# A change to a kernel

A Trainium2 kernel in raw Bass. Each change is traced through the code before it is run; then its result is given, and at the end why.

## The inputs

From the reference program:

~~~python
kernel_name = 'mk_decoder_preln_d1_seqx_r4_586e8d'
~~~

The reference program's inputs, by name, type and shape:

~~~text
x: float32 [4, 512, 256]
ctx_1024: float32 [4, 512, 256]
mask_BxS2_bk1: bool [4, 512]
L0_attn_W_Q: float32 [16, 64, 256]
L0_attn_W_K: float32 [16, 64, 256]
L0_attn_W_V: float32 [16, 64, 256]
L0_attn_W_O: float32 [16, 256, 64]
L0_xattn_Wq: float32 [256, 256]
L0_xattn_bq: float32 [256]
L0_xattn_Wk: float32 [256, 256]
L0_xattn_bk: float32 [256]
L0_xattn_Wv: float32 [256, 256]
L0_xattn_bv: float32 [256]
L0_xattn_Wo: float32 [256, 256]
L0_xattn_bo: float32 [256]
L0_ffn_wqkv: float32 [2, 256, 1536]
L0_ffn_q_scale: float32 [2, 64]
L0_ffn_k_scale: float32 [2, 64]
L0_ffn_wo: float32 [2, 512, 256]
L0_ffn_ln_g: float32 [2, 256]
L0_ffn_ln_b: float32 [2, 256]
L0_ffn_w1: float32 [2, 256, 1364]
L0_ffn_b1: float32 [2, 1364]
L0_ffn_w2: float32 [2, 682, 256]
L0_ffn_b2: float32 [2, 256]
~~~

## The kernel

This version passes the check below. Parts that the changes do not touch are left out, as marked.

~~~python
from contextlib import ExitStack
import numpy as np
import concourse.bass as bass
from concourse import mybir
F32 = mybir.dt.float32
F32R = mybir.dt.float32r
U8 = mybir.dt.uint8
ALU = mybir.AluOpType
ACT = mybir.ActivationFunctionType
AX = mybir.AxisListType
P = 128
B, S, D = 4, 512, 256
T = S // P
# ... lines 14 to 18 left out
XH, XDH = 16, 16
DEPTH, FH, FDH = 2, 8, 64
INNER = FH * FDH
FPAIRS = FH // 2
HID = int(D * 4 * 2 / 3)
NF = 6
FT = -(-HID // NF)
# ... lines 26 to 30 left out
NORM_EPS = 1e-12
TRI = [P * (i + 1) for i in range(T)]
S_TILES = ((3,), (2,), (1, 0))
TRI_AT = [sum(TRI[:i]) for i in range(T + 1)]
# ... lines 35 to 37 left out
LOC = 2 * P
LOC_N = P + LOC * (T - 1)
GELU_T = 2
WINDOWS = {"Sa": (0, 1), "Sb": (2, 3)}
def loc_at(w):
    return 0 if w == 0 else P + LOC * (w - 1)
# ... lines 44 to 69 left out
def build(nc, a, out, x2_dram):
    with ExitStack() as ctx:
        def sem(name):
            return ctx.enter_context(nc.semaphore(name))
# ... lines 74 to 92 left out
        stats = sbt(ctx, "stats", [P, 2, T, 12])
        mv = sbt(ctx, "mv", [P, 2, T, 2])
        rstd = sbt(ctx, "rstd", [P, 2, T])
        ab = ExitStack()
# ... lines 97 to 99 left out
        x = sbt(ab, "x", [P, B, T, D])
# ... lines 101 to 103 left out
        xnT = sbt(ab, "xnT", [P, E2, B, S])
        xwq = sbt(ab, "xwq", [P, E2, D])
        xwo = sbt(ab, "xwo", [P, E2, D])
        xbo = sbt(ab, "xbo", [P, D])
        xbq = sbt(ab, "xbq", [P, E2])
        xmask = sbt(ab, "xmask", [P, B, T], U8)
        xkeep = sbt(ab, "xkeep", [P, B, T])
        heads = sbt(ab, "heads", [P, P])
        kvm = sbt(ab, "kvm", [P, B, E2, P])
# ... lines 113 to 123 left out
        zT = sbt(ab, "zT", [P, B, PAIRS, S])
        woT = sbt(ab, "woT", [P, PAIRS, D])
        causal = sbt(ab, "causal", [P, S])
        xwkv = sbt(ab, "xwkv", [P, E2, 2 * D])
        xbkv = sbt(ab, "xbkv", [P, 2 * D])
# ... lines 129 to 133 left out
        q2 = sbt(r1, "q2", [P, 2, S], F32R)
        aw = sbt(r1, "aw", [P, 3, E2, 2 * P])
        k_round = sbt(r1, "k_round", [P, S], F32R)
        k2 = sbt(r1, "k2", [P, 2, S], F32R)
# ... lines 138 to 149 left out
        ab.close()
# ... lines 151 to 155 left out
        w2 = sbt(ctx, "w2", [FT, NF, D])
        wo = sbt(ctx, "wo", [P, FPAIRS, D])
# ... lines 158 to 170 left out
        hnT = sbt(raw, "hnT", [P, E2, S])
        raw.close()
        gl = sbt(ctx, "gl", [P, GELU_T, S])
        hid = sbt(ctx, "hid", [FT, NF, S])
        loT = sbt(ctx, "loT", [P, FPAIRS, S])
        local = sbt(ctx, "local", [P, LOC])
        lp = sbt(ctx, "lp", [P, 2, 2, LOC_N])
        lpT = sbt(ctx, "lpT", [P, 2, LOC_N])
        lmax = sbt(ctx, "lmax", [P, 2, 2, T])
        lneg = sbt(ctx, "lneg", [P, 2, 2, T])
        lden = sbt(ctx, "lden", [P, 2, 2, T])
        lrden = sbt(ctx, "lrden", [P, 2, 2, T])
# ... lines 183 to 187 left out
        tab = [sbt(ctx, f"tab{l}", [P, 4, T, FDH]) for l in range(DEPTH)]
        rot = tab[DEPTH - 1]
# ... lines 190 to 194 left out
        ss = sbt(ctx, "ss", [P, 2, FH])
        rn = sbt(ctx, "rn", [P, 2, T, 2, FH])
        lqT = sbt(ctx, "lqT", [P, FPAIRS, T, P])
        lkT = sbt(ctx, "lkT", [P, FPAIRS, T, P])
# ... lines 199 to 229 left out
        l_tab, l_ss, l_ssm, l_neg, l_rden = (
            sem(n) for n in ("l_tab", "l_ss", "l_ssm", "l_neg", "l_rden"))
        l_sq, l_exp = sem("l_sq"), sem("l_exp")
        l_q, l_rn, l_kadd, l_k, l_prob = (sem(n) for n in ("l_q", "l_rn", "l_kadd", "l_k", "l_prob"))
# ... lines 234 to 237 left out
        passed_v, passed_p = sem("passed_v"), sem("passed_p")
        NU = PAIRS * B
        K_DMAS = 16 * 2 * 2
        def use_s(u, h, k):
            return k, 2 * u + h
        def use_x(b, e):
            return (3, b) if e == 0 else (4 + b % 2, b // 2)
        def use_t(u, h, k):
            n = 3 * h + k
            return 3 + n % 3, (3 if n % 3 == 2 else 2) * u + n // 3 + (B // 2 if n % 3 else B)
        def use_z(u):
            return 5, 3 * u + 2 + B // 2
        def use_q(u):
            return 6, u
        def use_v(u):
            return 7, 2 * u + 1
        def use_k(u):
            return 7, 2 * u
        count = [2 * NU] * 3 + [B + 2 * NU, B // 2 + 2 * NU, B // 2 + 3 * NU, NU, 2 * NU]
        plan = {}
        def take(key, bank):
            plan[key] = (bank, count[bank])
            count[bank] += 1
# ... lines 261 to 311 stand in the diff
                 ("awo", 2), ("norm2", 2), ("KV", 1), ("xq", 1), ("KV", 2), ("xo", 0), ("qadd", 1), ("kvs", 1),
                 ("kv", 3), ("xo", 1), ("xw", 0), ("y", 0), ("keys", 3), ("awo", 3), ("norm2", 3), ("xw", 1),
                 ("KV", 3), ("x1T", 2), ("x1T", 3), ("weights", 0), ("hT", 0), ("xq", 2), ("qadd", 2), ("kvs", 2),
                 ("xq", 3), ("tab", 0), ("y", 1), ("xo", 2), ("qadd", 3), ("qkv", 0, 0, "q"), ("kvs", 3),
                 ("qkv", 0, 0, "k"), ("qkv", 0, 0, "v"), ("qkv", 0, 1, "q"), ("xw", 2), ("xo", 3),
                 ("qkv", 0, 1, "k"), ("qkv", 0, 1, "v"), ("Tqk", 0, 0), ("xw", 3), ("y", 2), ("y", 3),
# ... lines 318 to 342 stand in the diff
            if what == "kv":
                for t in range(T):
                    turn(("kv", at[0], t), "c")
            if what == "KV":
                turn((what, *at), "x")
            if what in ("xq", "xo", "xw"):
                for e in range(2):
                    turn((what, at[0], e), "x")
            if what in ("x1T", "hT", "hnT"):
                for e in range(E2):
                    turn((what, at[0], e), "t")
            if what == "qkv":
                turn((at[2], at[0], at[1]), "g")
            if what == "wo" and at[0] < STEPS - 1 or what in ("wo_early", "w2"):
                turn((what.split("_")[0], *at), "g")
            if what == "w1":
                turn(("w1g", *at), "g")
                turn(("w1a", *at), "g")
            if what == "sh":
                turn(("sh", *at), "g")
            if what == "Tqk":
                turn(("Tq", *at), "t")
# ... lines 365 to 368 left out
            if what == "AV":
                turn(("O", at[0]), "g")
            if what in ("Sa", "Sb"):
# ... lines 372 to 400 left out
        def _(sp):
# ... lines 402 to 420 left out
            def layer_w1(l):
                sp.dma_start(w1_raw[:, :, :], a["w1"][l].rearrange("(k p) c -> p k c", p=P)).then_inc(ld_w1, 16)
            def layer_wo(l):
                sp.dma_start(wo[:, :, :], a["wo"][l].rearrange("(k p) c -> p k c", p=P)).then_inc(ld_lwo, 16)
            def layer_w2(l):
                main = a["w2"][l, 0:FT * (NF - 1), :].rearrange("(k p) c -> p k c", p=FT)
                sp.dma_start(w2[:, 0:NF - 1, :], main).then_inc(ld_w2, 16)
                sp.dma_start(w2[0:FL, NF - 1, :], a["w2"][l, FT * (NF - 1):HID, :]).then_inc(ld_w2, 16)
            sp.wait_ge(a_lo, 3)
            quad_weights(1)
            def other_half(u):
                sp.wait_ge(k_hi, u + 1)
                for h in range(2):
                    for half in range(2):
                        sp.dma_start(k2[half * ADH:(half + 1) * ADH, h].bitcast(F32),
# ... lines 436 to 477 left out
            for e in range(E2):
                wait_full(sp, plan["hnT", B - 3, e])
            layer_wqkv(1, 2, wv_next[:, :, :])
            for tp in range(2):
                wait_read(sp, plan["wo", B - 1, tp])
# ... lines 483 to 485 left out
            for tp in range(2):
                wait_full(sp, plan["w2", B - 1, tp])
# ... lines 488 to 490 left out
            wait_full(sp, plan["v", STEPS - 1, T - 1])
            sp.wait_ge(l_ssm, 2 * T * STEPS)
            for b in range(B):
                sp.dma_start(x2[:, b, :, :], x2_dram[b].rearrange("(t p) e -> p t e", p=P)).then_inc(x2_ld[b], 16)
            for b in range(B):
# ... lines 496 to 499 left out
                else:
                    for tp in range(2):
                        wait_read(sp, plan["w2", STEPS - B + b, tp])
# ... lines 503 to 506 left out
        def _(pool):
# ... lines 508 to 517 left out
                norm_rstd(b)
            def probabilities(u, j):
                for h in range(2):
                    pool.wait_ge(s_rden, 2 * u + (h + 1))
                    for i in range(T):
                        pr = probs[:, j % 2, h, TRI_AT[i]:TRI_AT[i + 1]]
                        ins = pool.tensor_tensor(pr, pr, rden[:, j % 2, h, i:i + 1].broadcast_to([P, TRI[i]]),
                                                 ALU.mult)
                    ins.then_inc(s_prob, 1)
            with pool.Fori(0, QUADS) as c:
                for j in range(QUNITS):
                    probabilities(c * QUNITS + j, j)
            def add_output_bias(b):
                if b == 0:
                    pool.wait_ge(ld_xw, 16 * 8)
                pool.wait_ge(ln_done, norm_no["norm2", b] + 1)
                for t in range(T):
                    ins = pool.tensor_tensor(x[:, b, t, :], x[:, b, t, :], xbo[:, :], ALU.add)
                ins.then_inc(bo_done, 1)
            def query_norms(s):
                pool.wait_ge(q_max, s + 1)
                pool.tensor_tensor(qss[:, s % 2, :], qss[:, s % 2, :], neg_half[:, 0:E2], ALU.pow).then_inc(q_rn, 1)
            def set_zeros():
# ... lines 541 to 554 stand in the diff
                pool.tensor_tensor(q3, q3, rb[:, 0, :], ALU.add).then_inc(l_q, 1)
            def inverse_norms(m, t, i):
                pool.wait_ge(l_ssm, 2 * (T * m + t) + i + 1)
                pool.tensor_tensor(rn[:, m % 2, t, i, :], ss[:, i, :], neg_half[:, 0:FH], ALU.pow).then_inc(l_rn, 1)
            def rotate_k(m, t):
                n = T * m + t + 1
                wait_read(pool, plan["k", m, t])
                k3 = ra[:, t % 2, 1, :]
                pool.tensor_tensor(k3, k3, rb[:, 1, :], ALU.add).then_inc(l_kadd, 1)
                inverse_norms(m, t, 1)
                pool.wait_ge(l_rn, 2 * n)
                pool.wait_ge(l_kadd, n)
                k3 = k3.rearrange("p (h d) -> p h d", d=FDH)
                r = rn[:, m % 2, t, 1, :].rearrange("p (h o) -> p h o", o=1).broadcast_to([P, FH, FDH])
                pool.tensor_tensor(k3, k3, r, ALU.mult).then_inc(l_k, 1)
            def mlp_rstd(m):
                pool.wait_ge(f_mv, T * (m + 1))
                pool.tensor_scalar(rstd[:, 0, :], mv[:, 0, :, 1], LN_EPS, None, ALU.add).then_inc(f_eps, 1)
                pool.wait_ge(f_eps, m + 1)
                pool.tensor_tensor(rstd[:, 0, :], rstd[:, 0, :], neg_half[:, 0:T], ALU.pow).then_inc(f_rstd, 1)
            def mlp_bias(m):
                l, b = divmod(m, B)
                pool.wait_ge(f_hn, m + 1)
                if b == 0:
                    pool.wait_ge(ld_small, 16 * (3 * DEPTH + 1 + l))
                if m >= STEPS - 2:
                    pool.wait_ge(x2_ld[b], 16)
                    xb = x2[:, b, :, :]
                    for t in range(T):
                        ins = pool.tensor_tensor(xb[:, t, :], xb[:, t, :], b2[:, :], ALU.add)
                    ins.then_inc(x2_b2, 1)
                    pool.wait_ge(x2_b2, m - (STEPS - 2) + 1)
                    pool.tensor_tensor(y[:, b, :, :], y[:, b, :, :], xb, ALU.add).then_inc(f_b2, 1)
                else:
                    for t in range(T):
                        ins = pool.tensor_tensor(y[:, b, t, :], y[:, b, t, :], b2[:, :], ALU.add)
                    ins.then_inc(f_b2, 1)
            def final_sum(b):
                for tp in range(2):
# ... lines 594 to 600 stand in the diff
                if what == "kvs":
                    query_norms(*at)
                if what == "weights" and at[0] == 0:
                    set_zeros()
                if what == "y":
                    norm_rstd(norm_no["y", at[0]])
                if what == "soft":
                    local_probabilities(*at)
                if what == "qkv" and at[2] == "q":
                    rotate_q(at[0], at[1])
                    inverse_norms(at[0], at[1], 0)
                if what == "qkv" and at[2] == "k":
                    rotate_k(at[0], at[1])
                if what == "norm":
                    mlp_rstd(*at)
                if what == "bias":
                    mlp_bias(*at)
                if what == "sum":
                    final_sum(*at)
        @block.scalar
        def _(act):
            def copy(dst, src):
                return act.activation(dst, src, ACT.Copy)
# ... lines 624 to 630 left out
            def round_q(u):
                bank = wait_full(act, use_q(u))
                copy(q2[0:ADH, 0, :], bank[0:ADH, :])
                copy(q2[ADH:P, 1, :], bank[ADH:P, :]).then_inc(q_hi, 1)
# ... lines 635 to 639 left out
            def evac_v(u, j):
                bank = wait_full(act, use_v(u))
                b, i = divmod(j % QUNITS, 2)
                copy(v[:, b % 2, 2 * i:2 * i + 2, :], bank[:, :].rearrange("p (t c) -> p t c", c=2 * P))\
                    .then_inc(read[use_v(u)[0]], 1)
            def exponentials(u, j, h):
                act.wait_ge(s_neg, 2 * u + (h + 1))
                for i in range(T):
                    pr = probs[:, j % 2, h, TRI_AT[i]:TRI_AT[i + 1]]
                    ins = act.activation(pr, pr, ACT.Exp, bias=negmax[:, j % 2, h, i:i + 1], scale=ADH ** -0.5,
                                         accum_out=den[:, j % 2, h, i:i + 1])
                ins.then_inc(s_exp, 1)
            def evac_pT(u, n):
                h, k = divmod(n, 3)
                bank = wait_full(act, use_t(u, h, k))
                at = KEYB_AT[T_TILES[k][0]]
                w = sum(KEYB[j] for j in T_TILES[k])
# ... lines 657 to 709 left out
            def queries(s):
                for e in range(E2):
                    bank = wait_full(act, plan["xq", s, e])
                    act.activation(qr[:, e, :], bank[:, :], ACT.Relu, bias=xbq[:, e:e + 1]).then_inc(q_relu, 1)
# ... lines 714 to 735 left out
            def evac_hT(m):
                for e in range(E2):
                    bank = wait_full(act, plan["hT", m, e])
                    copy(hT_hi[:, e, e:S + e], bank[:, :]).then_inc(h_hi, 1)
            def qkv_tile(m, t, what):
# ... lines 741 to 745 left out
                i = "qk".index(what)
# ... lines 747 to 754 left out
            def local_exponentials(u, h):
                m, j = divmod(u, FPAIRS)
                act.wait_ge(l_neg, 2 * u + h + 1)
                for w in range(T):
                    pr = lp[:, u % 2, h, loc_at(w):loc_at(w + 1)]
                    ins = act.activation(pr, pr, ACT.Exp, bias=lneg[:, u % 2, h, w:w + 1],
                                         scale=rn[:, m % 2, w, 0, 2 * j + h:2 * j + h + 1],
                                         accum_out=lden[:, u % 2, h, w:w + 1])
                ins.then_inc(l_exp, 1)
# ... lines 764 to 767 left out
            def evac_O(u):
                use = plan["O", u]
                bank = wait_full(act, use)
                copy(loT[:, FPAIRS - 1 - u % FPAIRS, :], bank[:, :]).then_inc(read[use[0]], 1)
            def split_w1(l):
                act.wait_ge(ld_w1, 16 * (l + 1))
                for e in range(E2):
                    copy(w1_hi[:, e, :], w1_raw[:, e, :]).then_inc(w1_hi_ok, 1)
            def evac_hnT(m):
                l = m // B
                if m:
                    wait_read(act, plan["w1a", m - 1, NF - 1])
                for e in range(E2):
                    use = plan["hnT", m, e]
                    bank = wait_full(act, use)
                    for dst, done in ((hnT, hn_hi), (hnT_hi, read[use[0]])):
                        act.activation(dst[:, e, :], bank[:, :], ACT.Identity, bias=lnb[:, l, e:e + 1],
                                       scale=lng[:, l, e:e + 1]).then_inc(done, 1)
            def gates(m, f):
                use = plan["w1g", m, f]
                bank = wait_full(act, use)
                if f >= GELU_T:
                    wait_read(act, plan["w1a", m, f - GELU_T])
# ... lines 791 to 797 stand in the diff
                    keys(*at)
                if what == "xq":
                    queries(*at)
                if what == "qadd":
                    query_squares(*at)
                if what == "xo":
                    evac_xo(*at)
                if what == "weights":
                    round_weights(*at)
                if what == "w1_parts":
                    split_w1(*at)
                if what == "hT":
                    if at[0] == 0:
                        act.wait_ge(set1, SET1)
                    evac_hT(*at)
                if what == "qkv":
                    qkv_tile(*at)
                if what == "Tqk":
                    evac_tq(*at)
                if what == "exp":
                    local_exponentials(*at)
                if what == "T":
                    evac_T(*at)
                if what == "AV":
                    evac_O(*at)
                if what == "hnT":
# ... lines 824 to 826 left out
                if what == "w1":
                    gates(*at)
        @block.vector
        def _(dve):
            def norm_stats(n, src):
                for t in range(T):
                    dve.bn_stats(stats[:, n % 2, t, 0:6], src[:, t, :]).then_inc(ln_stats, 1)
                dve.wait_ge(ln_stats, T * (n + 1))
                for t in range(T):
                    dve.bn_aggr(mv[:, n % 2, t, :], stats[:, n % 2, t, 0:6]).then_inc(ln_mv, 1)
            def norm_apply(n, src, dst):
                dve.wait_ge(ln_mv, T * (n + 1))
                dve.wait_ge(ln_rstd, n + 1)
                for t in range(T):
                    ins = dve.tensor_scalar(dst[:, t, :], src[:, t, :], mv[:, n % 2, t, 0:1], rstd[:, n % 2, t:t + 1],
                                            ALU.subtract, ALU.mult)
# ... lines 843 to 852 left out
            def rest_of_q(u):
                bank = wait_full(dve, use_q(u))
                dve.wait_ge(q_hi, u + 1)
                dve.tensor_tensor(q2[ADH:P, 0, :], bank[0:ADH, :], q2[0:ADH, 0, :], ALU.subtract)
                dve.tensor_tensor(q2[0:ADH, 1, :], bank[ADH:P, :], q2[ADH:P, 1, :], ALU.subtract)\
# ... lines 858 to 864 left out
            def masked_scores(u, j, h):
# ... lines 866 to 877 left out
                dve.tensor_scalar(negmax[:, j % 2, h, :], rowmax[:, j % 2, h, :], -ADH ** -0.5, None, ALU.mult)\
                    .then_inc(s_neg, 1)
            def inverse_sums(u, j, h):
                dve.wait_ge(s_exp, 2 * u + (h + 1))
                dve.reciprocal(rden[:, j % 2, h, :], den[:, j % 2, h, :]).then_inc(s_rden, 1)
            def evac_pT(u, n):
                h, k = divmod(n, 3)
                bank = wait_full(dve, use_t(u, h, k))
                at = KEYB_AT[T_TILES[k][0]]
                w = sum(KEYB[j] for j in T_TILES[k])
# ... lines 888 to 952 left out
            dve.tensor_scalar(xkeep[:, :, :], xmask[:, :, :], -1.0, 1.0, ALU.mult, ALU.add).then_inc(k_keep, 1)
# ... lines 954 to 978 left out
            def keys(b):
# ... lines 980 to 983 left out
                norm = knorm[:, b % 2, :, :]
                dve.tensor_reduce(norm.rearrange("p t h -> p (t h)"),
# ... lines 986 to 988 left out
                dve.tensor_scalar(norm, norm, NORM_EPS, None, ALU.max).then_inc(k_rec, 1)
                dve.wait_ge(k_rec, 3 * b + 1)
                dve.reciprocal(norm, norm).then_inc(k_rec, 1)
                dve.wait_ge(k_rec, 3 * b + 2)
                dve.wait_ge(k_keep, 1)
                keep = xkeep[:, b, :].rearrange("p (t o) -> p t o", o=1).broadcast_to([P, T, XH])
                dve.tensor_tensor(norm, norm, keep, ALU.mult).then_inc(k_rec, 1)
                dve.wait_ge(k_rec, 3 * b + 3)
                k3 = kf[:, b % 2, :, :].rearrange("p t (h d) -> p (t h) d", d=XDH)
                r = norm.rearrange("p t h -> p (t h)").rearrange("p (g o) -> p g o", o=1)\
                    .broadcast_to([P, T * XH, XDH])
                dve.tensor_tensor(k3, k3, r, ALU.mult).then_inc(k_done, 1)
            def mask_kv(b):
                use = plan["KV", b]
                bank = wait_full(dve, use)
                for e in range(E2):
                    ins = dve.tensor_tensor(kvm[:, b, e, :], bank[:, e * P:(e + 1) * P], heads[:, :], ALU.mult)
# ... lines 1006 to 1017 left out
            def scale_kv(s):
                dve.wait_ge(q_sq, 2 * s + 2)
                dve.tensor_scalar(qss[:, s % 2, :], qss[:, s % 2, :], NORM_EPS ** 2, None, ALU.max).then_inc(q_max, 1)
                dve.wait_ge(q_rn, s + 1)
                wait_read(dve, plan["KV", s])
                for e in range(E2):
                    dve.tensor_scalar(kvs[:, s % 2, e, :], kvm[:, s, e, :], qss[:, s % 2, e:e + 1], None, ALU.mult)\
# ... lines 1025 to 1036 left out
            def tables(l):
                H = FDH // 2
                for i in range(2):
                    sc = qk_scale[:, l, i, :].rearrange("p (o d) -> p o d", o=1)
                    by = 1.0 if i else QK_SCALE
                    dve.scalar_tensor_tensor(tab[l][:, 2 * i, :, :], rot[:, 2 * i, :, :], by,
                                             sc.broadcast_to([P, T, FDH]), ALU.mult, ALU.mult).then_inc(l_tab, 1)
                    for lo, other in ((0, H), (H, 0)):
                        dve.scalar_tensor_tensor(tab[l][:, 2 * i + 1, :, lo:lo + H], rot[:, 2 * i + 1, :, lo:lo + H],
                                                 by, sc[:, :, other:other + H].broadcast_to([P, T, H]),
                                                 ALU.mult, ALU.mult).then_inc(l_tab, 1)
# ... lines 1048 to 1053 left out
            def evac_hT(m):
                for e in range(E2):
                    use = plan["hT", m, e]
                    bank = wait_full(dve, use)
                    dve.wait_ge(h_hi, E2 * m + e + 1)
                    dve.tensor_tensor(hT_lo[:, e, e:S + e], bank[:, :], hT_hi[:, e, e:S + e], ALU.subtract)\
                        .then_inc(read[use[0]], 1)
            def qkv_tile(m, t, what):
                n = T * m + t
                l = m // B
                i = "qk".index(what)
                use = plan[what, m, t]
                bank = wait_full(dve, use)
                dve.wait_ge(l_sq, 2 * n + i + 1)
                src = bank[:, :].rearrange("p (h d) -> p h d", d=FDH)
                cos = tab[l][:, 2 * i, t:t + 1, :].broadcast_to([P, FH, FDH])
                dve.tensor_tensor(ra[:, t % 2, i, :].rearrange("p (h d) -> p h d", d=FDH), src, cos, ALU.mult)
                if n:
                    dve.wait_ge(l_kadd if i else l_q, n)
                swapped = bank[:, :].rearrange("p (h a d) -> p h a d", a=2, d=FDH // 2)[:, :, ::-1, :]
                sin = tab[l][:, 2 * i + 1, t:t + 1, :].broadcast_to([P, FH, FDH])\
                    .rearrange("p h (a d) -> p h a d", a=2)
                dve.tensor_tensor(rb[:, i, :].rearrange("p (h a d) -> p h a d", a=2, d=FDH // 2), swapped, sin,
                                  ALU.mult).then_inc(read[use[0]], 1)
                if n:
                    dve.wait_ge(l_rn, 2 * (n - 1) + i + 1)
# ... lines 1080 to 1086 stand in the diff
                dst = lkT[:, t] if m % 2 else lkT[:, :, t]
                dve.tensor_copy(dst, bank[:, :].rearrange("p (j s) -> p j s", s=P)).then_inc(read[use[0]], 1)
            def rest_of_w1(l):
                for e in range(E2):
                    dve.wait_ge(w1_hi_ok, E2 * l + e + 1)
                    dve.tensor_tensor(w1_lo[:, e, :], w1_raw[:, e, :], w1_hi[:, e, :], ALU.subtract)\
                        .then_inc(w1_lo_ok, 1)
            def rest_of_hnT(m):
                for e in range(E2):
                    dve.wait_ge(hn_hi, E2 * m + e + 1)
                    wait_read(dve, plan["hnT", m, e])
                    dve.tensor_tensor(hnT_lo[:, e, :], hnT[:, e, :], hnT_hi[:, e, :], ALU.subtract).then_inc(hn_lo, 1)
            def local_scores(u, part):
                m, j = divmod(u, FPAIRS)
                for h in range(2):
                    use = plan["S", u, h, part]
                    bank = wait_full(dve, use)
                    at = 0
                    for w in WINDOWS[part]:
                        lo, hi = loc_at(w), loc_at(w + 1)
                        ins = dve.tensor_tensor_reduce(
                            lp[:, u % 2, h, lo:hi], bank[:, at:at + hi - lo], local[:, LOC - (hi - lo):LOC], 1.0,
                            -3e38, ALU.add, ALU.max, lmax[:, u % 2, h, w:w + 1])
                        at += hi - lo
                    ins.then_inc(read[use[0]], 1)
                if part == "Sa":
                    return
                if j == 0:
                    dve.wait_ge(l_rn, 2 * T * (m + 1))
                for h in range(2):
                    for part in WINDOWS:
# ... lines 1118 to 1127 stand in the diff
                dve.tensor_copy(lpT[:, h, S:LOC_N], bank[:, 0:LOC_N - S]).then_inc(read[use[0]], 1)
            def add_to_y(what, m, tp):
                use = plan[what, m, tp]
                bank = wait_full(dve, use)
                ys = y[:, m % B, 2 * tp:2 * tp + 2, :]
                dve.tensor_tensor(ys, bank[:, :].rearrange("p (t e) -> p t e", e=D), ys, ALU.add)\
                    .then_inc(read[use[0]], 1)
            def mlp_stats(m):
                for tp in range(2):
                    wait_read(dve, plan["wo", m, tp])
                for t in range(T):
                    dve.bn_stats(stats[:, 0, t, 0:6], y[:, m % B, t, 0:P]).then_inc(f_stats, 1)
            def mlp_norm(m):
                bank = wait_full(dve, plan["sh", m])
                for t in range(T):
                    dve.bn_stats(stats[:, 0, t, 6:12], bank[:, t * P:(t + 1) * P]).then_inc(f_stats, 1)
                dve.wait_ge(f_stats, 2 * T * (m + 1))
                for t in range(T):
                    dve.bn_aggr(mv[:, 0, t, :], stats[:, 0, t, :]).then_inc(f_mv, 1)
            def mlp_apply(m):
                b = m % B
                dve.wait_ge(f_mv, T * (m + 1))
                dve.wait_ge(f_rstd, m + 1)
                use = plan["sh", m]
                bank = psum[use[0]]
                for t in range(T):
                    ins = dve.tensor_scalar(hn[:, t, P:D], bank[:, t * P:(t + 1) * P], mv[:, 0, t, 0:1],
                                            rstd[:, 0, t:t + 1], ALU.subtract, ALU.mult)
                ins.then_inc(read[use[0]], 1)
                for t in range(T):
                    ins = dve.tensor_scalar(hn[:, t, 0:P], y[:, b, t, 0:P], mv[:, 0, t, 0:1], rstd[:, 0, t:t + 1],
                                            ALU.subtract, ALU.mult)
                ins.then_inc(f_hn, 1)
            def hidden(m, f):
                use = plan["w1a", m, f]
                wait_read(dve, plan["w1g", m, f])
                bank = wait_full(dve, use)
# ... lines 1165 to 1171 stand in the diff
                if what == "kv":
                    add_kv_bias(*at)
                if what == "norm2":
                    norm2_apply(*at)
                if what == "keys":
                    keys(*at)
                if what == "KV":
                    mask_kv(*at)
                if what == "xq":
                    queries(*at)
                if what == "qadd":
                    add_queries(*at)
                if what == "kvs":
                    scale_kv(*at)
                if what == "xw":
                    add_cross(*at)
                if what == "y":
                    norm_apply(norm_no["y", at[0]], x[:, at[0]], y[:, at[0]])
                if what == "weights":
                    rest_of_weights(*at)
                if what == "w1_parts":
                    rest_of_w1(*at)
                if what == "tab":
# ... lines 1195 to 1197 left out
                if what == "hT":
                    evac_hT(*at)
                if what == "hnT":
                    rest_of_hnT(*at)
                if what == "qkv" and at[2] != "v":
                    qkv_tile(*at)
                if what == "Tqk":
                    evac_tk(*at)
                if what in ("Sa", "Sb"):
                    if at[0] == 0 and what == "Sa":
                        dve.wait_ge(ld_local, 16)
                    local_scores(at[0], what)
                if what == "soft":
                    local_inverse_sums(*at)
                if what == "T":
                    evac_T(*at)
                if what == "wo":
                    add_to_y("wo", *at)
                if what == "stats":
                    mlp_stats(*at)
                if what == "norm":
                    mlp_norm(*at)
                if what == "apply":
                    mlp_apply(*at)
                if what == "w1":
# ... lines 1223 to 1225 left out
                if what == "w2":
                    dve.wait_ge(f_b2, at[0] + 1)
                    add_to_y("w2", *at)
        @block.tensor
        def _(pe):
# ... lines 1231 to 1260 left out
            def scores(u, h):
# ... lines 1262 to 1265 left out
                for k, blocks in enumerate(S_TILES):
                    bank = wait_free(pe, use_s(u, h, k))
                    at = 0
                    for i in blocks:
                        n = max(TRI[i], LOC)
                        cols = slice(i * P, (i + 1) * P)
                        ins = product(bank[:, at:at + n], [(k_rest[:, h, cols], q2[:, h, 0:n]),
                                                           (k2[:, h, cols], q2[:, h, 0:n])])
                        at += TRI[i]
                    ins.then_inc(full[k], 1)
            def transposes(u, j, n):
                h, k = divmod(n, 3)
# ... lines 1278 to 1288 left out
            def weighted_values(u, j):
                for k in range(3):
                    wait_read(pe, use_t(u, 1, k))
                b, i = divmod(j, 2)
# ... lines 1293 to 1408 left out
            def transposed_y(m):
                l, b = divmod(m, B)
                if l:
                    for tp in range(2):
                        wait_read(pe, plan["w2", m - B, tp])
                else:
                    pe.wait_ge(ln_done, norm_no["y", b] + 1)
                for e in range(E2):
                    use = plan["hT", m, e]
# ... lines 1418 to 1421 left out
            def qkv_tile(m, t, what):
                l = m // B
                if t == 0:
                    if what == "q":
                        for e in range(E2):
                            wait_read(pe, plan["hT", m, e])
                    if m % B == 0:
                        pe.wait_ge(w_lo, 3 * l + "qkv".index(what) + 1)
                use = plan[what, m, t]
                bank = wait_free(pe, use)
                cols = slice("qkv".index(what) * INNER, ("qkv".index(what) + 1) * INNER)
# ... lines 1433 to 1436 left out
            def transposed_qk(m, t):
                for i, (what, done) in enumerate((("Tq", l_q), ("Tk", l_k))):
# ... lines 1439 to 1441 left out
                    for j in range(FPAIRS):
                        ins = pe.transpose(bank[:, j * P:(j + 1) * P], ra[:, t % 2, i, j * P:(j + 1) * P], ident[:, :])
                    ins.then_inc(full[use[0]], 1)
            def local_scores(u, part):
                m, j = divmod(u, FPAIRS)
                if j == 0 and part == "Sa":
# ... lines 1448 to 1463 left out
            def local_transposes(u, h):
                pe.wait_ge(l_prob, 2 * u + h + 1)
                for k in range(2):
# ... lines 1467 to 1469 left out
                    for c in (2 * k, 2 * k + 1):
                        for w in range(c, min(c + 2, T)):
                            lo = loc_at(w) + (P if w == c and w else 0)
                            ins = pe.transpose(bank[:, at:at + P], lp[:, u % 2, h, lo:lo + P], ident[:, :])
                            at += P
                    ins.then_inc(full[use[0]], 1)
            def local_values(u):
                m, j = divmod(u, FPAIRS)
# ... lines 1478 to 1483 left out
                for c in range(T):
                    n = LOC if c < T - 1 else P
                    for h in range(2):
                        rows = slice(h * FDH, (h + 1) * FDH)
                        cols = slice((2 * j + h) * FDH, (2 * j + h + 1) * FDH)
                        ins = mm(bank[rows, c * P:c * P + n], lv[:, m % 2, c, cols],
                                 lpT[:, h, c * LOC:c * LOC + n], start=c == 0, stop=c == T - 1, skip_group_check=True)
                ins.then_inc(full[use[0]], 1)
            def output_part(m, tp, pairs=range(FPAIRS)):
                wait_read(pe, plan["O", m * FPAIRS + pairs[-1]])
                if m % B == 0:
                    pe.wait_ge(ld_lwo, 16 * (m // B + 1))
                use = plan["wo", m, tp]
                bank = wait_free(pe, use) if 0 in pairs else psum[use[0]]
                for i in range(2):
                    t = 2 * tp + i
                    for k in pairs:
                        ins = mm(bank[:, i * D:(i + 1) * D], loT[:, FPAIRS - 1 - k, t * P:(t + 1) * P], wo[:, k, :],
                                 start=i == 0 and k == 0, stop=i == 1 and k == FPAIRS - 1, skip_group_check=True)
                if FPAIRS - 1 in pairs:
                    ins.then_inc(full[use[0]], 1)
            def shifted_half(m):
                if m == 0:
                    pe.wait_ge(ld_shift, 16)
                for tp in range(2):
                    wait_read(pe, plan["wo", m, tp])
                use = plan["sh", m]
# ... lines 1511 to 1515 left out
            def transposed_norm(m):
                pe.wait_ge(f_hn, m + 1)
                for e in range(E2):
                    use = plan["hnT", m, e]
                    bank = wait_free(pe, use)
                    for t in range(T):
                        ins = pe.transpose(bank[:, t * P:(t + 1) * P], hn[:, t, e * P:(e + 1) * P], ident[:, :])
                    ins.then_inc(full[use[0]], 1)
            def hidden_part(m, f):
                if f == 0:
                    pe.wait_ge(hn_lo, E2 * (m + 1))
                    if m % B == 0:
                        pe.wait_ge(w1_lo_ok, E2 * (m // B + 1))
                rows = frows(f)
                for what, lo in (("w1g", HID + f * FT), ("w1a", f * FT)):
                    use = plan[what, m, f]
                    bank = wait_free(pe, use)
                    product(bank[0:rows, :], [(w[:, e, lo:lo + rows], h[:, e, :]) for e in range(E2)
                                              for w, h in ((w1_hi, hnT_lo), (w1_lo, hnT_hi), (w1_hi, hnT_hi))])\
                        .then_inc(full[use[0]], 1)
            def second_part(m, tp):
                for f in range(NF - 3, NF):
                    wait_read(pe, plan["w1a", m, f])
                if m % B == 0:
                    pe.wait_ge(ld_w2, 32 * (m // B + 1))
                use = plan["w2", m, tp]
                bank = wait_free(pe, use)
                for i in range(2):
                    t = 2 * tp + i
# ... lines 1545 to 1551 stand in the diff
                    keys_values(*at)
                if what == "x1T":
                    norm2_T(*at)
                if what == "KV":
                    k_t_v(*at)
                if what == "xq":
                    queries(*at)
                if what == "xo":
                    cross_values(*at)
                if what == "xw":
                    cross_output(*at)
                if what == "hT":
                    transposed_y(*at)
                if what == "qkv":
                    qkv_tile(*at)
                if what == "Tqk":
                    transposed_qk(*at)
                if what in ("Sa", "Sb"):
                    local_scores(at[0], what)
                if what == "T":
                    local_transposes(*at)
                if what == "AV":
                    local_values(*at)
                if what == "wo_early":
                    output_part(*at, range(FPAIRS - 1))
                if what == "wo":
                    output_part(*at, range(FPAIRS - 1, FPAIRS) if at[0] == STEPS - 1 else range(FPAIRS))
                if what == "sh":
                    shifted_half(*at)
                if what == "hnT":
                    transposed_norm(*at)
                if what == "w1":
                    hidden_part(*at)
                if what == "w2":
                    second_part(*at)
def kernel(x, ctx_1024, mask_BxS2_bk1, L0_attn_W_Q, L0_attn_W_K, L0_attn_W_V, L0_attn_W_O, L0_xattn_Wq, L0_xattn_bq,
# ... lines 1588 to 1599 left out
    arrays = {
# ... lines 1601 to 1609 left out
        "wqkv": L0_ffn_wqkv, "q_scale": L0_ffn_q_scale, "k_scale": L0_ffn_k_scale, "wo": L0_ffn_wo,
        "ln_g": by_rows(L0_ffn_ln_g), "ln_b": by_rows(L0_ffn_ln_b), "w1": L0_ffn_w1, "b1": hidden_rows(L0_ffn_b1),
        "w2": L0_ffn_w2, "b2": L0_ffn_b2,
# ... lines 1613 to 1616 left out
    for name, value in arrays.items():
# ... lines 1618 to 1625 left out
~~~

## The check

Each version is built for the chip and then run in the instruction-level simulator with its race detector on. The run must end, and the outputs must be finite and agree with the reference within bounds. A version can fail by a data race, a semaphore race, a deadlock, NaN or inf, wrong values, a read of memory that it has not written, or a refusal by the build. The simulator fills memory that was never written with NaN and refuses most reads of bytes that still belong to an earlier tile.

## Change 1, to the kernel above

~~~diff
--- before.py
+++ after.py
@@ -261,51 +261,46 @@
         STEPS = DEPTH * B
         SET1 = 2
         UNITS = STEPS * FPAIRS
-        SLOTS = ("Sa wo_0 Tqk Sb q wo_1 k T0 stats sh e0 T1 norm e1 AV v apply soft bias",
-                 "Sa hnT Tqk Sb q hid_0 k T0 hid_1 e0 T1 hid_2 e1 AV v soft",
-                 "Sa hid_3 Tqk Sb q hid_4 k T0 hid_5 e0 T1 e1 AV v hT soft",
-                 "w2_0 Tqk q Sa k Sb T0 e0 T1 w2_1 e1 AV v soft")
-        MLP = ("stats", "sh", "norm", "apply", "hnT", "bias")
-        TILES = T * STEPS
-        def slot(m, j):
-            u = m * FPAIRS + j
-            tile = T * (m + 1) + j + 1
-            names = SLOTS[j].split()
-            if j == 0 and m % B == 1:
-                names = ["w1_parts"] + names
-            if j == T - 1 and m == B - 2:
-                names = ["weights"] + names
-            if (m, j) == (0, 2):
-                names = names + ["tab"]
-            if m == STEPS - 1 and j in (1, 2):
-                names = names + [f"sum_{j - 1}"]
+        STEP_PE = ("Sa1 wo0@-1 Tqk0@1 Sb1 q1@1 wo1@-1 k1@1 Ta0 sh@-1 Tb0 AV0 v1@1 "
+                   "Sa2 hnT@-1 Tqk1@1 Sb2 q2@1 hid0@-1 k2@1 Ta1 hid1@-1 Tb1 hid2@-1 AV1 v2@1 "
+                   "Sa3 hid3@-1 Tqk2@1 Sb3 q3@1 hid4@-1 k3@1 Ta2 hid5@-1 Tb2 AV2 v3@1 hT@2 "
+                   "w20@-1 Tqk3@1 q0@2 Sa0@1 k0@2 Sb0@1 Ta3 Tb3 w21@-1 AV3 v0@2")
+        STEP_DVE = ("wparts Sa1 wo0@-1 Tqk0@1 Sb1 q1@1 wo1@-1 k1@1 Ta0 stats@-1 Tb0 norm@-1 apply@-1 fa1 fb1 "
+                    "Sa2 hnT@-1 Tqk1@1 Sb2 q2@1 hid0@-1 k2@1 Ta1 hid1@-1 Tb1 hid2@-1 fa2 fb2 "
+                    "Sa3 hid3@-1 Tqk2@1 Sb3 q3@1 hid4@-1 k3@1 Ta2 hid5@-1 Tb2 hT@2 fa3 fb3 tab@4 "
+                    "weights@2 w20@-1 Tqk3@1 q0@2 Sa0@1 k0@2 Sb0@1 Ta3 Tb3 w21@-1 fa0@1 fb0@1")
+        STEP_ACT = ("wparts Tqk0@1 q1@1 k1@1 Ta0 ea1 Tb0 eb1 AV0 v1@1 "
+                    "hnT@-1 Tqk1@1 q2@1 hid0@-1 k2@1 Ta1 hid1@-1 ea2 Tb1 hid2@-1 eb2 AV1 v2@1 "
+                    "hid3@-1 Tqk2@1 q3@1 hid4@-1 k3@1 Ta2 hid5@-1 ea3 Tb2 eb3 AV2 v3@1 hT@2 "
+                    "weights@2 Tqk3@1 q0@2 k0@2 Ta3 ea0@1 Tb3 eb0@1 AV3 v0@2")
+        STEP_POOL = ("q1@1 k1@1 norm@-1 fa1 fb1 bias@-1 q2@1 k2@1 fa2 fb2 q3@1 k3@1 fa3 fb3 q0@2 k0@2 fa0@1 fb0@1")
+        MLP = ("stats", "sh", "norm", "apply", "hnT", "hT", "bias")
+        def step_items(cycle, m):
             items = []
-            for name in names:
-                what, _, i = name.partition("_")
-                if name in ("q", "k", "v") and tile < TILES:
-                    items.append(("qkv", *divmod(tile, T), name))
-                if name == "Tqk" and tile - 1 < TILES:
-                    items.append(("Tqk", *divmod(tile - 1, T)))
-                if name == "hT" and m + 2 < STEPS:
-                    items.append(("hT", m + 2))
-                if name in ("Sa", "Sb", "soft") and u + 1 < UNITS:
-                    items.append((name, u + 1))
-                if name in ("e0", "e1") and u + 1 < UNITS:
-                    items.append(("exp", u + 1, int(name[1])))
-                if name in ("T0", "T1"):
-                    items.append(("T", u, int(name[1])))
-                if name == "AV":
-                    items.append(("AV", u))
-                if name in MLP and m:
-                    items.append((name, m - 1))
-                if what in ("wo", "hid", "w2") and m:
-                    items.append(({"hid": "w1"}.get(what, what), m - 1, int(i)))
-                if name in ("weights", "tab"):
-                    items.append((name, 1))
-                if name == "w1_parts":
-                    items.append((name, m // B))
-                if what == "sum":
-                    items.append((what, int(i)))
+            for token in cycle.split():
+                name, _, lead = token.partition("@")
+                n = m + int(lead or 0)
+                what = name[:2] if name[:2] == "w2" else name.rstrip("012345")
+                i = int(name[len(what):] or 0)
+                u = n * FPAIRS + i
+                if not 0 <= n < STEPS:
+                    continue
+                if what in ("q", "k", "v"):
+                    items.append(("qkv", n, i, what))
+                if what in ("Sa", "Sb", "AV"):
+                    items.append((what, u))
+                if what in ("ea", "eb", "fa", "fb", "Ta", "Tb"):
+                    items.append(({"e": "exp", "f": "soft", "T": "T"}[what[0]], u, "ab".index(what[1])))
+                if what in ("Tqk", "wo", "hid", "w2"):
+                    items.append(({"hid": "w1"}.get(what, what), n, i))
+                if what in MLP:
+                    items.append((what, n))
+                if what == "weights" and n == B:
+                    items.append((what, 1))
+                if what == "tab" and n == B:
+                    items.append((what, 1))
+                if what == "wparts" and n % B == 0:
+                    items.append(("w1_parts", n // B))
             return items
         cross = [("awo", 0), ("norm2", 0), ("kv", 0), ("keys", 0), ("awo", 1), ("x1T", 0), ("norm2", 1), ("kv", 1),
                  ("KV", 0), ("keys", 1), ("x1T", 1), ("kv", 2), ("xq", 0), ("keys", 2), ("qadd", 0), ("kvs", 0),
@@ -318,25 +313,25 @@
                  ("qkv", 0, 2, "q"), ("qkv", 0, 2, "k"), ("Tqk", 0, 1), ("qkv", 0, 2, "v"), ("qkv", 0, 3, "q"),
                  ("qkv", 0, 3, "k"), ("Tqk", 0, 2), ("qkv", 0, 3, "v"), ("hT", 1), ("qkv", 1, 0, "q"),
                  ("Tqk", 0, 3), ("Sa", 0), ("qkv", 1, 0, "k"), ("Sb", 0), ("qkv", 1, 0, "v"), ("exp", 0, 0),
-                 ("exp", 0, 1), ("soft", 0)]
+                 ("exp", 0, 1), ("soft", 0, 0), ("soft", 0, 1)]
         norm_no = {key: B + i for i, key in enumerate(k for k in cross if k[0] in ("norm2", "y"))}
         assert [k[1:] for k in cross if k[0] in ("awo", "xw")] == [k[1:] for k in norm_no]
-        closing = [("wo_early", 7, 0), ("wo_early", 7, 1), ("wo", 7, 0), ("wo", 7, 1), ("stats", 7), ("sh", 7),
-                 ("norm", 7), ("w2", 6, 0), ("apply", 7), ("w2", 6, 1), ("hnT", 7), ("w1", 7, 0), ("w1", 7, 1),
-                 ("w1", 7, 2), ("w1", 7, 3), ("w1", 7, 4), ("bias", 7), ("w1", 7, 5), ("w2", 7, 0), ("w2", 7, 1)]
-        order = list(cross)
-        for m in range(STEPS):
-            for j in range(FPAIRS):
-                order += slot(m, j)
-        order = [item for item in order if item not in (("w2", 6, 0), ("w2", 6, 1), ("AV", UNITS - 1))]
-        order += [("wo_early", 7, 0), ("AV", UNITS - 1), ("wo_early", 7, 1)]
-        order += [item for item in closing if item[0] != "wo_early"]
+        closing = [("sum", 0), ("sum", 1), ("wo_early", 7, 0), ("AV", UNITS - 1), ("wo_early", 7, 1), ("wo", 7, 0),
+                   ("wo", 7, 1), ("stats", 7), ("sh", 7), ("norm", 7), ("w2", 6, 0), ("apply", 7), ("w2", 6, 1),
+                   ("hnT", 7), ("w1", 7, 0), ("w1", 7, 1), ("w1", 7, 2), ("w1", 7, 3), ("w1", 7, 4), ("bias", 7),
+                   ("w1", 7, 5), ("w2", 7, 0), ("w2", 7, 1)]
+        placed = set(cross) | set(closing)
+        def order_of(cycle):
+            middle = [item for m in range(-2, STEPS + 2) for item in step_items(cycle, m) if item not in placed]
+            return cross + middle + closing
+        pe_order, dve_order, act_order, pool_order = (
+            order_of(cycle) for cycle in (STEP_PE, STEP_DVE, STEP_ACT, STEP_POOL))
         banks = {"g": (2, 5, 6, 7), "t": (3, 4), "a": (0, 1), "c": (5, 6, 7), "x": (2, 5, 0, 1)}
         turns = {which: 0 for which in banks}
         def turn(key, which):
             take(key, banks[which][turns[which] % len(banks[which])])
             turns[which] += 1
-        for what, *at in order:
+        for what, *at in pe_order:
             if what == "awo":
                 for tp in range(2):
                     turn(("awo", at[0], tp), "a")
@@ -541,14 +536,13 @@
                 wait_early(pool)
                 pool.memset(hT_hi[:, 1, 0:1].bitcast(F32), 0.0).then_inc(set1, 1)
                 pool.memset(hT_lo[:, 1, 0:1].bitcast(F32), 0.0).then_inc(set1, 1)
-            def local_probabilities(u):
-                for h in range(2):
-                    pool.wait_ge(l_rden, 2 * u + h + 1)
-                    pr = lp[:, u % 2, h, 0:P]
-                    pool.tensor_tensor(pr, pr, lrden[:, u % 2, h, 0:1].broadcast_to([P, P]), ALU.mult)
-                    pr = lp[:, u % 2, h, P:LOC_N].rearrange("p (w c) -> p w c", c=LOC)
-                    r = lrden[:, u % 2, h, 1:T].rearrange("p (w o) -> p w o", o=1).broadcast_to([P, T - 1, LOC])
-                    pool.tensor_tensor(pr, pr, r, ALU.mult).then_inc(l_prob, 1)
+            def local_probabilities(u, h):
+                pool.wait_ge(l_rden, 2 * u + h + 1)
+                pr = lp[:, u % 2, h, 0:P]
+                pool.tensor_tensor(pr, pr, lrden[:, u % 2, h, 0:1].broadcast_to([P, P]), ALU.mult)
+                pr = lp[:, u % 2, h, P:LOC_N].rearrange("p (w c) -> p w c", c=LOC)
+                r = lrden[:, u % 2, h, 1:T].rearrange("p (w o) -> p w o", o=1).broadcast_to([P, T - 1, LOC])
+                pool.tensor_tensor(pr, pr, r, ALU.mult).then_inc(l_prob, 1)
             def rotate_q(m, t):
                 wait_read(pool, plan["q", m, t])
                 q3 = ra[:, t % 2, 0, :]
@@ -594,7 +588,7 @@
                     wait_read(pool, plan["w2", STEPS - B + b, tp])
                 pool.wait_ge(x2_ld[b], 16)
                 pool.tensor_tensor(y[:, b, :, :], y[:, b, :, :], x2[:, b, :, :], ALU.add).then_inc(fin_done, 1)
-            for what, *at in order:
+            for what, *at in pool_order:
                 if what == "norm2":
                     norm_rstd(norm_no["norm2", at[0]])
                     add_output_bias(*at)
@@ -791,7 +785,7 @@
                 rows = frows(f)
                 act.activation(gl[0:rows, f % GELU_T, :], bank[0:rows, :], ACT.Gelu,
                                bias=b1[0:rows, m // B, 1, f:f + 1]).then_inc(read[use[0]], 1)
-            for what, *at in order:
+            for what, *at in act_order:
                 if what == "x1T":
                     evac_x1T(*at)
                 if what == "keys":
@@ -1080,7 +1074,8 @@
                 dve.tensor_reduce(ss[:, i, :], sq[:, i, :].rearrange("p (h d) -> p h d", d=FDH), AX.X, ALU.add)\
                     .then_inc(l_ss, 1)
                 dve.wait_ge(l_ss, 2 * n + i + 1)
-                dve.tensor_scalar(ss[:, i, :], ss[:, i, :], NORM_EPS ** 2, None, ALU.max).then_inc(l_ssm, 1)
+                dve.scalar_tensor_tensor(ss[:, i, :], ss[:, i, :], NORM_EPS ** 2, ss[:, i, :], ALU.max, ALU.max)\
+                    .then_inc(l_ssm, 1)
             def evac_tk(m, t):
                 use = plan["Tk", m, t]
                 bank = wait_full(dve, use)
@@ -1118,10 +1113,9 @@
                         wait_read(dve, plan["S", u, h, part])
                     dve.scalar_tensor_tensor(lneg[:, u % 2, h, :], lmax[:, u % 2, h, :], -1.0,
                                              rn[:, m % 2, :, 0, 2 * j + h], ALU.mult, ALU.mult).then_inc(l_neg, 1)
-            def local_inverse_sums(u):
-                for h in range(2):
-                    dve.wait_ge(l_exp, 2 * u + h + 1)
-                    dve.reciprocal(lrden[:, u % 2, h, :], lden[:, u % 2, h, :]).then_inc(l_rden, 1)
+            def local_inverse_sums(u, h):
+                dve.wait_ge(l_exp, 2 * u + h + 1)
+                dve.reciprocal(lrden[:, u % 2, h, :], lden[:, u % 2, h, :]).then_inc(l_rden, 1)
             def evac_T(u, h):
                 use = plan["T", u, h, 1]
                 bank = wait_full(dve, use)
@@ -1165,7 +1159,7 @@
                 rows = frows(f)
                 dve.scalar_tensor_tensor(hid[0:rows, f, :], bank[0:rows, :], b1[0:rows, m // B, 0, f:f + 1],
                                          gl[0:rows, f % GELU_T, :], ALU.add, ALU.mult).then_inc(read[use[0]], 1)
-            for what, *at in order:
+            for what, *at in dve_order:
                 if what == "awo":
                     add_attention(*at)
                     norm2_stats(*at)
@@ -1545,7 +1539,7 @@
                     ins = product(bank[:, i * D:(i + 1) * D],
                                   [(hid[0:frows(f), f, t * P:(t + 1) * P], w2[0:frows(f), f, :]) for f in range(NF)])
                 ins.then_inc(full[use[0]], 1)
-            for what, *at in order:
+            for what, *at in pe_order:
                 if what == "awo":
                     attention_output(*at)
                 if what == "kv":
~~~

### Trace

1. Hunks in order.
 (a) `SLOTS`/`slot` become four per-engine strings with `step_items(cycle, m)`. This sets the order of every item on each queue, and of `w1_parts`, `weights`, `tab`.
 (b) `cross` ends in `("soft", 0, 0), ("soft", 0, 1)`. `closing` gains `sum` and `AV`. `order_of` runs m from -2 to STEPS+1 and drops `placed` items. PSUM uses are taken from `pe_order`.
 (c) `local_probabilities(u, h)` loses its loop (`l_rden`, `l_prob`, `lp`, `lrden`).
 (d) Pool, ACT, DVE and PE loop over their own lists.
 (e) The clamp of `ss` becomes `scalar_tensor_tensor`, incrementing `l_ssm`.
 (f) `local_inverse_sums(u, h)` loses its loop (`l_exp`, `l_rden`).

2. Token parsing. `w20@-1` gives what `w2`, i 0, n = m-1. `hid5@-1` gives `("w1", m-1, 5)`. `Sa0@1` gives u = 4(m+1). `tab@4` fires when m+4 = 4, so m = 0, after the third part, as before. `weights@2` fires at m = 2, the old `m == B - 2`. `AV3` at m = 7 is u = 31; it is in `closing`, so it is dropped from the middle and emitted between the two `wo_early`. For m = 8, `sh@-1`, `hid*@-1` and `w2*@-1` have n = 7 and all stand in `closing`. At m = 7, `w20@-1` is `("w2", 6, 0)`, also in `closing`. Every kind checked here appears exactly once.

3. Does the softmax chain still cross the queues without a cycle? In DVE cycle m, `Sb1` gives `l_neg`. ACT then runs `ea1`, `eb1`, giving `l_exp`, and DVE `fa1 fb1` give `l_rden`. Pool `fa1 fb1` give `l_prob` for PE `Ta1 Tb1`, which lie later in PE's string. The counts 2u+h+1 still rise by one per (u, h) in order: u = 0 comes from `cross`, u = 1 from cycle 0, and u = 31 from `fa3` at m = 7. Nothing here waits on itself.

4. The rotation chain. DVE `q2@1` waits for `l_q` of the previous tile; Pool's previous is `q1@1`, ahead of `norm@-1 fa1 fb1 bias@-1`. Pool `norm` needs `f_mv` from DVE `norm@-1`, which stands before `apply` and `fa1`. Pool `bias@-1` needs `f_hn`, from `apply`, before DVE `Sa2`. DVE `Sb0@1` waits for `l_rn` at 8(m+2), since its step is m+1: the tiles up to `q3@1 k3@1`, which Pool runs before `fa3`. DVE's `fa3` comes before `Sb0@1`. This closes as well.

5. The clamp: `max(max(ss, eps), ss)` equals the old value, in place, fp32, SBUF inputs from the same tile and thus the same start quadrant, so the Trainium skill's VectorE warning on inputs in different quadrants does not apply. `l_ssm` still rises once per tile and i.

6. Is `wparts` at the old place? The removed code was `if j == 0 and m % B == 1: names = ["w1_parts"] + names` with `(name, m // B)`: layer 0 at m = 1, layer 1 at m = 5. The new code has no lead on the token, so n = m, and tests `n % B == 0`: layer 0 at m = 0, layer 1 at m = 4. Both moved one whole cycle earlier, on ACT and on DVE.

7. What still uses layer 0 at cycle 4? The MLP tokens carry `@-1`, so cycle 4 runs `wo`, `sh`, `hnT`, `hid0..hid5`, `w2` for step 3, whose layer is 3 // 4 = 0. `hidden_part(3, f)` reads `w1_hi` and `w1_lo`, both single buffers without a layer index. `wparts` is the first token in `STEP_ACT` and `STEP_DVE`, so on those queues `w1_parts(1)` precedes every item of step 3's MLP. In the old list it came after all of them.

8. Follow ACT at cycle 4. `split_w1(1)` does `act.wait_ge(ld_w1, 16 * (l + 1))`, that is 32: the second `layer_w1` load must have landed. DVE's first item is `rest_of_w1(1)`, which waits for `w1_hi_ok` at 3 and then 4, coming only from this ACT item. Until then DVE cannot run `wo0@-1` (step 3), nor `Sa1`.

9. When does SP issue `layer_w1(1)`? The call stands in omitted lines. The printed part of SP's queue has `wait_read(sp, plan["wo", B - 1, tp])`, then lines 483 to 485, then `wait_full(sp, plan["w2", B - 1, tp])`, then lines 488 to 490. `plan["wo", 3, tp]` is read by DVE `add_to_y("wo", 3, tp)`, now behind `rest_of_w1(1)`. `plan["w2", 3, tp]` is later still.
 - Load after either wait: ACT waits for `ld_w1` 32, SP for DVE's read of `wo` 3, DVE for `w1_hi_ok`, ACT again. PE stalls on `S` banks and on `wait_read`. That is a closed cycle.
 - Load earlier (in lines 436 to 477): `w1_hi` and `w1_lo` take layer 1 before step 3 uses them.

10. Would the earlier load be a race? `hidden_part(3, 0)` waits for `hn_lo` at 8, raised by DVE after `rest_of_w1(1)`, so the PE reads are ordered after the writes. No guard for m = 3 asks which layer is present: `if m % B == 0` is false. Step 3 would then multiply by layer 1's weights, giving finite wrong values if no check stops the run first.

11. Which branch? The other per-layer reloads are grouped at these points, after step 3's `wo` and `w2`. `layer_w2(1)` overwrites `w2` and needs the latter wait. The old position at m = 5, just past step 3's last `w2`, fits a load issued there.

12. At cycle 0, `w1_parts(0)` only needs the first load, whose place is also unseen. PE reads `w1` first in cycle 1 behind `w1_lo_ok` 2, so an early split is harmless if that load is independent of later items.

13. Weighing. The certain fault is `w1_parts(1)` placed one cycle before step 3's MLP is done with layer 0. On either branch the check fails. With the load behind SP's waits on step 3, ACT, DVE and SP wait on each other; with an earlier load, values come out wrong if no check stops the run first. The forecast is a deadlock at cycle 4, wrong values being second.

Verdict before the run: it deadlocks (chance of passing: 4 in 100).

### Result

The version deadlocked.

~~~text
DeadlockException: Deadlock detected!
simulate(): machine quiescent with 24 timeline(s) still parked — deadlock:
  core 0 I-10619: parked on SemWait { wait: SyncWait { sync_type: semaphore, id: 108, ant_name: Some("read0"), wait_mode: sem_ge_imm, wait_value: Some(110), wait_reg: None }, receive_overhead_ns: 12 }
  core 0 I-2445: parked on SemWait { wait: SyncWait { sync_type: semaphore, id: 169, ant_name: Some("ld_w1"), wait_mode: sem_ge_imm, wait_value: Some(32), wait_reg: None }, receive_overhead_ns: 8 }
  core 0 I-278: parked on SemWait { wait: SyncWait { sync_type: semaphore, id: 114, ant_name: Some("read6"), wait_mode: sem_ge_imm, wait_value: Some(70), wait_reg: None }, receive_overhead_ns: 0 }
  core 0 I-5499: parked on SemWait { wait: SyncWait { sync_type: semaphore, id: 176, ant_name: Some("w1_hi_ok"), wait_mode: sem_ge_imm, wait_value: Some(3), wait_reg: None }, receive_overhead_ns: 7 }
[cut]
~~~

## Trying a fix

Steps 6 to 9 found this: `w1_parts(1)` in cycle 4. I-2445 parks at `ld_w1` 32, `split_w1(1)`'s wait; I-5499 parks at `w1_hi_ok` 3, `rest_of_w1(1)`'s first. `read6` 70 is likely SP's wait on `wo` of step 3. `read0` 110 belongs to I-10619; the message is cut.

~~~diff
--- before.py
+++ after.py
@@ -266,9 +266,9 @@
                    "Sa3 hid3@-1 Tqk2@1 Sb3 q3@1 hid4@-1 k3@1 Ta2 hid5@-1 Tb2 AV2 v3@1 hT@2 "
                    "w20@-1 Tqk3@1 q0@2 Sa0@1 k0@2 Sb0@1 Ta3 Tb3 w21@-1 AV3 v0@2")
-        STEP_DVE = ("wparts Sa1 wo0@-1 Tqk0@1 Sb1 q1@1 wo1@-1 k1@1 Ta0 stats@-1 Tb0 norm@-1 apply@-1 fa1 fb1 "
+        STEP_DVE = ("wparts@-1 Sa1 wo0@-1 Tqk0@1 Sb1 q1@1 wo1@-1 k1@1 Ta0 stats@-1 Tb0 norm@-1 apply@-1 fa1 fb1 "
                     "Sa2 hnT@-1 Tqk1@1 Sb2 q2@1 hid0@-1 k2@1 Ta1 hid1@-1 Tb1 hid2@-1 fa2 fb2 "
                     "Sa3 hid3@-1 Tqk2@1 Sb3 q3@1 hid4@-1 k3@1 Ta2 hid5@-1 Tb2 hT@2 fa3 fb3 tab@4 "
                     "weights@2 w20@-1 Tqk3@1 q0@2 Sa0@1 k0@2 Sb0@1 Ta3 Tb3 w21@-1 fa0@1 fb0@1")
-        STEP_ACT = ("wparts Tqk0@1 q1@1 k1@1 Ta0 ea1 Tb0 eb1 AV0 v1@1 "
+        STEP_ACT = ("wparts@-1 Tqk0@1 q1@1 k1@1 Ta0 ea1 Tb0 eb1 AV0 v1@1 "
                     "hnT@-1 Tqk1@1 q2@1 hid0@-1 k2@1 Ta1 hid1@-1 ea2 Tb1 hid2@-1 eb2 AV1 v2@1 "
                     "hid3@-1 Tqk2@1 q3@1 hid4@-1 k3@1 Ta2 hid5@-1 ea3 Tb2 eb3 AV2 v3@1 hT@2 "
~~~

With `@-1`, n is m - 1, so `w1_parts` 0 and 1 fall in cycles 1 and 5, their old places. Step 3 has then finished with layer 0, and SP's waits on it can be met. Each part still appears once, and `w1_lo_ok` counts stay the same. The remaining risk is a second fault in the new per-engine orders or the new clamp, which cycle 4 hid; the printed orders show none. Chance of passing: 88 in 100.

The patched version passed the check.

The run confirms that `wparts@-1` on `STEP_DVE` and `STEP_ACT` removes the deadlock and that the rest of the change passes; the patched version was not run on a chip. The patch cures the fault. It takes back only the move of the two splits from cycles 1 and 5 to cycles 0 and 4, and keeps the rest of the four per-engine orders. That `read6` 70 is SP's wait on `wo` of step 3 was a guess at left-out lines.

## Why change 1 failed

In-order queues and semaphore waits must not close a cycle; here the cycle runs through `split_w1(1)`'s wait for `ld_w1` 32 and SP's waits on step 3. That the second `layer_w1` load stands behind those SP waits is inferred, since its call is in left-out lines; the messages show only that it had not arrived. Before the change, `m % B == 1` put the split in cycle 5, after step 3's last `w2` on every queue that runs it. A chip would hang too (not run): the Trainium skill, in Debugging Trainium Hangs, names unsatisfiable semaphore waits as a cause.

The trace in hindsight. The forecast was right, by the real cause. Steps 6 to 9 decided it and hold in what they read from printed lines. The result settles the doubt of steps 9 and 11: the second load had not arrived, so the early-load branch of step 10 did not occur. The wrong values of that branch were a conditional second outcome; the patched version, with the split after step 3's last `w2`, does not have it. Steps 9, 11 and 12 rested on the left-out place of the `layer_w1` calls. Step 11 is false in one point: it groups the other per-layer reloads after step 3's `wo` and `w2`, but the printed `layer_wqkv(1, 2, wv_next[:, :, :])` stands before those waits, behind `wait_full(sp, plan["hnT", B - 3, e])`, which is step 1. The forecast does not depend on it.

To carry over. When one shared schedule is rewritten as per-engine token strings with step offsets, recompute in which cycle each per-layer item fires, and check that no user of the previous layer's single buffer, and no item that a wait before the reload needs, stands behind it on its own queue or on a queue that it holds up.
